# A change to a kernel

A Trainium2 kernel in raw Bass. Each change is traced through the code before it is run; then its result is given, and at the end why.

## The inputs

The reference program's inputs, by name, type and shape:

~~~text
L0_attn_x: float32 [8, 512, 128]
L0_attn_Wq: float32 [128, 128]
L0_attn_bq: float32 [128]
L0_attn_Wk: float32 [128, 128]
L0_attn_bk: float32 [128]
L0_attn_Wv: float32 [128, 128]
L0_attn_bv: float32 [128]
L0_attn_Wp: float32 [128, 128]
L0_attn_bp: float32 [128]
L0_attn_lambda_q1: float32 [8, 1, 8]
L0_attn_lambda_k1: float32 [8, 1, 8]
L0_attn_lambda_q2: float32 [8, 1, 8]
L0_attn_lambda_k2: float32 [8, 1, 8]
L0_ffn_router_weight: float32 [8, 128]
L0_ffn_ff_pre_act_weight: float32 [8, 512, 128]
L0_ffn_gate_weight: float32 [8, 512, 128]
L0_ffn_ff_post_act_weight: float32 [8, 128, 512]
L1_attn_W_K: float32 [16, 64, 128]
L1_attn_W_Q: float32 [16, 64, 128]
L1_attn_W_V: float32 [16, 64, 128]
L1_attn_W_O: float32 [128, 1024]
L1_ffn_router_w: float32 [128, 8]
L1_ffn_router_bias: float32 []
L1_ffn_gate_w: float32 [8, 128, 64]
L1_ffn_up_w: float32 [8, 128, 64]
L1_ffn_down_w: float32 [8, 64, 128]
L1_ffn_s_gate_w: float32 [128, 256]
L1_ffn_s_up_w: float32 [128, 256]
L1_ffn_s_down_w: float32 [256, 128]
~~~

## The kernel

This version passes the check below. Parts that the changes do not touch are left out, as marked.

~~~python
from collections import Counter
import numpy as np
import concourse.bass as bass
from concourse import mybir
from concourse.alu_op_type import AluOpType as ALU
F32 = mybir.dt.float32
F32R = mybir.dt.float32r
BF16 = mybir.dt.bfloat16
I32 = mybir.dt.int32
U32 = mybir.dt.uint32
ACT = mybir.ActivationFunctionType
AX = mybir.AxisListType
NB = 8
NT = 32
E = 8
# ... lines 16 to 49 left out
class Engine:
# ... lines 51 to 53 left out
    def wait_ge(self, sem, value):
        if value > self.seen.get(sem.name, 0):
            self.e.wait_ge(sem, value)
            self.seen[sem.name] = value
class Signal:
    def __init__(self, nc, name, marks, step=1):
        self.sem = nc.alloc_semaphore(name)
# ... lines 61 to 65 left out
    def inc(self, *mark):
        assert self.marks[self.n] == mark, (self.sem.name, self.marks[self.n], mark)
        self.n += 1
        return self.sem, self.step
    def at(self, *mark):
        return self.sem, self.value[mark]
class Chain:
    def __init__(self, nc, name):
        self.sem = nc.alloc_semaphore(name)
        self.n = 0
    def inc(self):
        self.n += 1
        return self.sem, 1
    def last(self):
        return self.sem, self.n
class Load:
    def __init__(self, nc, name):
        self.sem = nc.alloc_semaphore(name)
        self.n = 0
    def inc(self):
        self.n += 1
        return self.sem, 16
    def at(self, n):
        return self.sem, 16 * n
def schedule():
# ... lines 91 to 107 left out
    def route(b):
# ... lines 109 to 121 left out
        fill("chosen", "r", b)
        yield
        fill("choose", "r", b)
        add("ahead", b)
# ... lines 126 to 144 left out
    def beside(b, at):
        Gr, p = 4 * b + at // 4, b - 1
        if at % 4 == 0:
            units = [("shift", Gr + 1)] if Gr + 1 < NG else []
# ... lines 149 to 157 left out
    def behind(b, at):
        Gr, p, n = 4 * b + at // 4, b - 1, b + 2
        if at % 4 == 2 and Gr + 1 < NG:
            add("land", Gr + 1)
        if at % 4 == 3 and Gr + 2 < NG:
            add("parts", Gr + 2)
        if at == 15 and b > 0:
            fill("choose", "r", p)
            add("ahead", p)
        if b + 1 < NB:
            for m, when in enumerate((0, 0, 2, 2, 2, 2, 2, 2)):
                if when == at:
                    add("stack", b + 1, m)
        if n < NB:
            if at in (0, 2):
                add("ln2", "p", n, at // 2)
            if at in (4, 5):
                add("scale", "p", n, at - 4)
            if at == 12:
                add("bias_x", n)
        if b > 0:
            if at in (4, 6):
                add("ln2", "r", p, at // 2 - 2)
# ... lines 181 to 185 left out
            if b == NB - 1:
                if at in (7, 9, 10, 13):
                    add({7: "spans", 9: "lines", 10: "rows_of", 13: "locate"}[at], 0)
                for n, (kind, when) in enumerate(((k, w) for k, w in zip(("weights", "rows") * 4,
                                                                         (11, 11, 12, 12, 13, 14, 15, 15)))):
                    if at == when:
                        add(kind, n // 2)
            if at == 14:
                fill("chosen", "r", p)
        if b > 1:
            if at == 6:
                add("rows_at", p - 1)
            for t, when in enumerate((7, 8, 9, 10) if b == NB - 1 else (8, 10, 12, 14)):
                if at == when:
                    add("scatter", p - 1, t)
        if at in (9, 13):
            add("clear", b, at // 4 - 2)
    add("zero", 0)
    for unit in (("ones_of_v",), ("ln", "p", 0), ("zero_more",), ("apply", "p", 0), ("ln", "p", 1), ("turn", 0),
                 ("apply", "p", 1), ("q", 0), ("low", "q", 0), ("k", 0), ("low", "k", 0), ("lam",), ("turn", 1)):
        add(*unit)
    for m in range(8):
        add("stack", 0, m)
    add("v", 0)
    add("q", 1)
    for m in range(8, 16):
        add("stack", 0, m)
    add("low", "q", 1)
    add("consts")
    for n, more in enumerate(([("k", 1)], [("low", "k", 1)], [("v", 1), ("zero", 1)], [])):
        for unit in quarter(0, n) + more:
            add(*unit)
    add("parts", 0)
    for n in range(4):
        for unit in quarter(1, n):
            add(*unit)
        if n == 0:
            add("shift", 0)
# ... lines 224 to 231 left out
    for Gr in range(NG):
# ... lines 233 to 358 left out
        for part in side:
# ... lines 360 to 385 left out
    for part in side:
# ... lines 387 to 400 left out
        for late, to in ((0, b + 1), (16, b)):
# ... lines 402 to 505 left out
def program(nc, T, out):
# ... lines 507 to 511 left out
    PE, DVE, ACTE, POOL, SP = (Engine(e) for e in (nc.tensor, nc.vector, nc.scalar, nc.gpsimd, nc.sync))
    V, S, G, M, Q = nc.vector, nc.scalar, nc.gpsimd, nc.tensor, nc.sync
    def sb(name, shape, dt=F32):
        return nc.alloc_sbuf_tensor(name, shape, dt)
    def dram(name, shape, dt=F32):
        return nc.dram_tensor(name, shape, dt, kind="Internal").ap()
    def whole(t):
        return t[tuple(slice(None) for _ in t.shape)]
    ar1 = sb("ar1", [128, 16384])
# ... lines 521 to 526 left out
    ar1r, ar2r = all_r[:, 0:16384], all_r[:, 16384:24576]
# ... lines 528 to 544 left out
    ln_sets = [[sb(f"ln_{n}{i}", [128, *d]) for n, d in (("st", (4, 6)), ("mv", (4, 2)), ("ve", (4,)), ("rs", (4,)),
# ... lines 546 to 573 left out
    segm = sb("segm", [128, 256])
    xsT = sb("xsT", [128, 512])
    zrow = sb("zrow", [128, 512])
    wv1, wo1 = sb("wv1", [128, 1024]), sb("wo1", [128, 8, 128])
    gw1, uw1, dw1 = sb("gw1", [128, 768]), sb("uw1", [128, 768]), sb("dw1", [128, 6, 128])
    rt1, rb1 = sb("rt1", [128, E]), sb("rb1", [128, 1])
    nm1, den1, rd1 = (sb(n, [128, 8]) for n in ("nm1", "den1", "rd1"))
    xT4 = sb("xT4", [128, 4096])
    rows_in = [dram(f"rows_in{h}", [E * LIST[h], 128]) for h in range(2)]
    rows_out = [dram(f"rows_out{h}", [ROWS[h] + 1, 128]) for h in range(2)]
    ab = ar1r[:, :].rearrange("p (r s i n) -> p r s i n", r=2, s=2, i=8)
    qst = [ab[:, i, 0] for i in range(2)]
    kst = [ab[:, i, 1] for i in range(2)]
    def zero_rows(i, a):
        return ar1r[64 * a + 32:64 * a + 64, 8192 * i:8192 * i + 8192].bitcast(F32)
    vst = [ar2[:, 2048 * i:2048 * i + 2048].rearrange("p (k h c) -> p k h c", k=4, h=16) for i in range(2)]
    pt = [ar2[:, 4096 + 512 * i:4096 + 512 * i + 512] for i in range(NPT)]
    qkp = [xT4[:, 1024 * i:1024 * i + 1024].rearrange("p (a n) -> p a n", a=2) for i in range(2)]
    res = sb("res", [128, 512])
    mx = [sb(f"mx{i}", [128, 16]) for i in range(2)]
    mp = [sb(f"mp{i}", [128, 4, 8]) for i in range(2)]
    mT = [xT4[0:32, 2048 + 128 * i:2176 + 128 * i] for i in range(2)]
    rden = sb("rden", [128, 4, 4])
    aT = sb("aT", [128, 512])
    dq = [dram(f"dq{i}", [16, 18, 512]) for i in range(2)]
    dk = [dram(f"dk{i}", [16, 24, 512]) for i in range(2)]
    dm = [dram(f"dm{i}", [32, 128]) for i in range(2)]
    bST = [bank[0][:, :], bank[1][:, :], pS[0][:, 0:512]]
    bS, bO = [pS[0][:, 512:1024], pS[1][:, 0:512], pS[1][:, 512:1024]], bank[2]
    wx_at = [ar1[:, 5632:7168], ar2[:, 0:1536], xT4[:, 0:1536], xT4[:, 2304:3840]]
    wx = [t.rearrange("p (m f) -> p m f", m=3) for t in wx_at]
    xe, xe_r = ([a[:, 256 * i:256 * i + 256].rearrange("p (t d) -> p t d", d=128) for i in range(NWS)]
                for a in (ar1, ar1r))
    xeT = [ar1[:, 1024 + 256 * i:1280 + 256 * i] for i in range(2)]
    hT = [[ar1[:, 2048 + 1024 * i + 256 * f:2304 + 1024 * i + 256 * f] for f in range(4)] for i in range(2)]
    sg = [ar1[:, 4096 + 256 * i:4352 + 256 * i] for i in range(4)]
    eo = [ar1[:, n:n + 256] for n in (5120, 5376, 1536, 1792)]
    wx_rows = T["wx"].rearrange("e p m f -> (e p) (m f)")
# ... lines 612 to 617 left out
    v1 = [ar1[:, 4096 * i:4096 * i + 4096].rearrange("p (k f) -> p k f", k=4) for i in range(2)]
    yT = [[ar1[:, 8192 + 1024 * i + 512 * a:8704 + 1024 * i + 512 * a] for a in range(2)] for i in range(2)]
    pr_, pr_r = ([a[:, 10240 + 512 * i:10752 + 512 * i] for i in range(7)] + [c[:, 7680:8192]]
                 for a, c in ((ar1, ar2), (ar1r, ar2r)))
    pT = [ar1[:, 13824:16384], ar2[:, 4096:6656]]
    pT4 = [t.rearrange("p (k n) -> p k n", k=4) for t in pT]
    tbank = [bank[0], bank[1]]
    gw = [ar1[:, 2048 * i:2048 * i + 2048].rearrange("p (c n) -> p c n", c=4) for i in range(2)]
    aa = [ar1[:, 8192 + 3072 * i:11264 + 3072 * i].rearrange("p (c n) -> p c n", c=6) for i in range(2)]
# ... lines 627 to 630 left out
    xin = T["x"].rearrange("(t p) d -> p t d", p=128)
    oview = out.rearrange("(t p) d -> p t d", p=128)
    def B4(b):
        return slice(4 * b, 4 * b + 4)
# ... lines 635 to 664 left out
    def misc_free(*use):
        if use not in misc_before:
            return s_full.sem, 0
# ... lines 668 to 675 left out
    s_zp = Signal(nc, "zero_rows_by_pool", [(0,), (1,)])
    s_za = Signal(nc, "zero_rows_by_act", [(0,), (1,)])
# ... lines 678 to 740 left out
    a_zq, a_st0 = Load(nc, "a_zq"), Load(nc, "a_st_first")
    a_dq, a_dk, a_dm, a_st, a_ones, a_ms = (
# ... lines 743 to 767 left out
    def st_done(b):
        return s_st.at(4 * b + 3, 3, 3)
# ... lines 770 to 775 left out
    def xn_free(stage, b):
        n = xn_users.index((XN[stage], b))
        return s_full.at(*xn_users[n - 1]) if n else (s_full.sem, 0)
# ... lines 779 to 795 left out
    def sync_program():
        def load(sem, dst, src):
            Q.dma_start(dst, src).then_inc(*sem.inc())
        def begin():
            load(a_x[0], x[:, 0:4, :], xin[:, 0:4, :])
            for dst, src in ((w0, "W0"), (bqk, "bqk"), (bvp, "bvp"), (lam, "lam")):
                load(a_w0, whole(dst), T[src])
            for i in range(2):
                load(a_zq, dq[i][:, 16:18, :], T["zeros"].rearrange("h (c n) -> h c n", c=2))
            for b in (1, 2):
                load(a_x[b], x[:, B4(b), :], xin[:, B4(b), :])
        def late(n):
# ... lines 808 to 810 left out
            elif n == 1:
                load(a_rt, rt0[:, :], T["rt0"])
            elif n == 2:
                load(a_cst, cst[:, :], T["cst"])
            else:
                t_, name = ((wv1, "wv1"), (wo1, "wo1"), (gw1, "gw1"), (uw1, "uw1"), (dw1, "dw1"), (rt1, "rt1"),
                            (rb1, "rb1"))[n - 7]
                load(a_w1, whole(t_), T[name])
        def qk_weights(a):
            if a == 0:
                SP.wait_ge(*low_done("k", NB - 1))
            elif a == 1:
                SP.wait_ge(*s_full.at("fin", NG - 1))
            else:
                SP.wait_ge(*s_full.at("at", NB - 4 + a))
            load(a_wqk, wqk[a], T["wqk1"][a])
        def q_rows(b):
            i = b % 2
            if b >= 2:
                SP.wait_ge(*stacked(4 * b - 5))
            SP.wait_ge(*s_hi.at("q", b))
            Q.dma_start(dq[i][:, 0:8, :], qkp[0][:, 0, :]).then_inc(*a_dq[i].inc())
            SP.wait_ge(*low_done("q", b))
            Q.dma_start(dq[i][:, 8:16, :], qkp[0][:, 1, :]).then_inc(*a_dq[i].inc())
        def k_rows(b):
# ... lines 836 to 838 left out
            if b >= 2:
                SP.wait_ge(*stacked(4 * b - 5))
            SP.wait_ge(*s_hi.at("k", b))
            for a in (0, 2):
                Q.dma_start(dk[i][:, 8 * a:8 * a + 8, :], qkp[1][:, 0, :]).then_inc(*a_dk[i].inc())
            SP.wait_ge(*low_done("k", b))
            Q.dma_start(dk[i][:, 8:16, :], qkp[1][:, 1, :]).then_inc(*a_dk[i].inc())
        def shift(Gr):
            i = Gr % 2
            SP.wait_ge(*s_mact.at("shift", Gr))
            if Gr >= 2:
                SP.wait_ge(*a_ms[i].at(2 * (Gr // 2)))
            Q.dma_start(dm[i], mT[i]).then_inc(*a_dm[i].inc())
        def clear(b, half):
            SP.wait_ge(*s_id.at("zrow"))
            h = list_of(b)
            at = 512 * (b - EARLY * h)
            rows = rows_in[h].rearrange("(e n) d -> e n d", e=E)[4 * half:4 * half + 4, at:at + 512, :]
            Q.dma_start(rows.rearrange("e (p r) d -> p e (r d)", p=128),
                        zrow[:, None, :].broadcast_to([128, 4, 512])).then_inc(*a_zero[b].inc())
        def outward(p):
            i, (h, w, n) = p % NEO, PASSES[p]
            at = 128 * rows_col(p)
            SP.wait_ge(*s_eo.at(p))
            Q.dma_start(rows_out[h][at:at + w, :].rearrange("(t p) d -> p t d", p=128),
                        eo[i][:, 0:w].rearrange("p (t d) -> p t d", d=128)).then_inc(*a_eo[i].inc())
        def gates_out(b):
            SP.wait_ge(*s_mact.at("gturn", b))
            Q.dma_start(gd[b].rearrange("e (t n) -> t e n", t=4), gT[b % 2][:, :]).then_inc(*a_gd[b].inc())
        def gates_in(b):
            i = b % 2
            SP.wait_ge(*a_gd[b].at(1))
            if b < 2:
                SP.wait_ge(*s_v.at(8 * (NB - 1) - 1, 3))
            else:
                SP.wait_ge(*s_aw.at(b - 2, 3))
            experts = gd[b].rearrange("(c a) n -> a c n", a=2)
            for a in range(2):
                Q.dma_start(gw[i][64 * a:64 * a + 64, :, :],
                            experts[a][None, :, :].broadcast_to([64, 4, 512])).then_inc(*a_gw[i].inc())
        def down(t):
            if t % 4 == 3:
                b = t // 4
                SP.wait_ge(*s_y.at(t - 1))
                SP.wait_ge(*s_mdve.at("down", t))
                Q.dma_start(oview[:, B4(b), :], x[:, B4(b), :]).then_inc(*a_out[b].inc())
        begin()
        mine = {"late": late, "q": q_rows, "k": k_rows, "shift_": shift, "clear": clear,
                "outward": outward, "wqk": qk_weights, "gturn": gates_out,
                "gates_in": gates_in, "down": down}
        for kind, key in order:
            if kind in mine:
                mine[kind](*key)
        for b in range(NB):
            SP.wait_ge(*a_out[b].at(1))
    def tensor_program():
        def turned(src, use):
            PE.wait_ge(*misc_free(*use))
            PE.wait_ge(*s_id.at("identf"))
            for t, s in enumerate(src[:, 128 * t:128 * t + 128] for t in range(4)):
# ... lines 899 to 903 left out
        def q_rows(b):
# ... lines 905 to 908 left out
        def k_rows(b):
# ... lines 910 to 921 left out
        def lam_():
            PE.wait_ge(*s_nlv.at("dve"))
            PE.wait_ge(*s_id.at("ones"))
            PE.wait_ge(*misc_free("lam"))
            M.matmul(misc[:, 0:1], onesf[0:8, :], lamw[:, 23:24], start=True, stop=True).then_inc(*s_full.inc("lam"))
        def scores(Gr, c):
            b, i, qb, a = Gr // 4, 2 * (Gr % 4) + c // 8, c % 8 // 2, c % 2
            n, rows = s_sc.no[Gr, c], slice(64 * a, 64 * a + 64)
            PE.wait_ge(*stacked(Gr))
            PE.wait_ge(*a_ones[b % 2].at(2))
            if n >= 3:
                PE.wait_ge(*s_mx.at(*s_mx.marks[n - 3]))
            M.matmul(bS[n % 3], qst[b % 2][rows, i, 128 * qb:128 * qb + 128], kst[b % 2][rows, i, :], start=True,
                     stop=True).then_inc(*s_sc.inc(Gr, c))
        def shift(Gr):
            i = Gr % 2
            PE.wait_ge(*s_mp.at(Gr))
            PE.wait_ge(*misc_free("shift", Gr))
            PE.wait_ge(*s_id.at("identf"))
            M.transpose(misc[0:32, 0:128].bitcast(F32R), mp[i][:, :, :].rearrange("p q c -> p (q c)").bitcast(F32R),
                        identr[:, :]).then_inc(*s_full.inc("shift", Gr))
        def exp_(Gr, kb, j):
            b, i, a = Gr // 4, 2 * (Gr % 4) + j // 2, j % 2
            n, rows = s_st.no[Gr, kb, j], slice(64 * a, 64 * a + 64)
            PE.wait_ge(*a_ones[b % 2].at(2))
            PE.wait_ge(*a_ms[Gr % 2].at(2 * (Gr // 2 + 1)))
            if n >= 3:
                PE.wait_ge(*s_ex.at(*s_ex.marks[n - 3]))
            if n == 0:
                PE.wait_ge(*s_kfree.at(0))
            M.matmul(bST[n % 3], kst[b % 2][rows, i, 128 * kb:128 * kb + 128], qst[b % 2][rows, i, :], start=True,
                     stop=True).then_inc(*s_st.inc(Gr, kb, j))
        def pv(Gr, kb, j):
            b, g = Gr // 4, Gr % 4
# ... lines 956 to 964 left out
        def at(b):
            PE.wait_ge(*s_diff.at(b))
            turned(att_r[b % 2], ("at", b))
# ... lines 968 to 990 left out
        def place(b):
            h = list_of(b)
            ahead = rsum[:, 4 * b + h:4 * b + h + 4, :]
# ... lines 994 to 998 left out
            M.matmul(misc[:, 128:160], onesf[:, :], ahead.rearrange("p t e -> p (t e)"), start=False,
# ... lines 1000 to 1042 left out
        def spread(what):
            if what == "more":
                src, use = rs8[:, 8:16], ("more",)
                PE.wait_ge(*s_try.at("more"))
            else:
                src, use = rq[:, 3:6, :].rearrange("p k e -> p (k e)"), ("hit", what)
                PE.wait_ge(*s_try.at(what))
            PE.wait_ge(*misc_free(*use))
            M.matmul(misc[:, 0:src.shape[-1]], onesf[:, :], src, start=True, stop=True).then_inc(*s_full.inc(*use))
# ... lines 1052 to 1073 left out
        def heads(b, r, a):
# ... lines 1075 to 1085 left out
            PE.wait_ge(*misc_free("heads", b, r, a))
            M.matmul(misc[:, :], wqk[2 * a + r // 4][:, 128 * k:128 * k + 128], xnT[b % 2][:, :], start=True,
                     stop=True).then_inc(*s_full.inc("heads", b, r, a))
        def scores1(u):
            b, r, qb = UNITS[u]
            s, w, i = u % 2, 128 * (qb + 1), (8 * b + r) % 2
            if u % 4 == 0:
                PE.wait_ge(*s_mdve.at("heads", b, r, 0))
# ... lines 1094 to 1177 left out
        mine = {"turn": turn, "q": q_rows, "k": k_rows, "v": v_rows, "lam": lam_, "scores": scores, "shift": shift,
# ... lines 1179 to 1183 left out
        for kind, key in order:
            if kind in mine:
                mine[kind](*key)
    c_dve_lam = (nc.alloc_semaphore("lam_min"), 1)
    LN_SET = {"p": 0, "c": 0, "r": 1, "d": 1}
    def scalar_program():
        def turn(b):
# ... lines 1191 to 1193 left out
            S.copy(xnT[b % 2][:, :], misc[:, :]).then_inc(*s_mact.inc("turn", b))
        def q_rows(b):
            ACTE.wait_ge(*s_full.at("q", b))
            if b:
                ACTE.wait_ge(*a_dq[(b - 1) % 2].at(2 * ((b - 1) // 2 + 1)))
            S.activation(qkp[0][:, 0, :].bitcast(F32R), misc[:, :], ACT.Identity,
                         bias=bqk[:, 0:1]).then_inc(*s_hi.inc("q", b))
        def k_rows(b):
            if b == 0:
                ACTE.wait_ge(*s_k0.at(0))
                S.activation(qkp[1][:, 0, :].bitcast(F32R), bank[0][:, :], ACT.Identity,
                             bias=bqk[:, 1:2]).then_inc(*s_hi.inc("k", 0))
                ACTE.wait_ge(*s_hi.at("k", 0))
                for a in (0, 2):
                    S.dma_start(dk[0][:, 8 * a:8 * a + 8, :], qkp[1][:, 0, :]).then_inc(*a_dk[0].inc())
                ACTE.wait_ge(*low_done("k", 0))
                S.dma_start(dk[0][:, 8:16, :], qkp[1][:, 1, :]).then_inc(*a_dk[0].inc())
                return
            ACTE.wait_ge(*s_full.at("k", b))
            ACTE.wait_ge(*a_dk[(b - 1) % 2].at(3 * ((b - 1) // 2 + 1)))
            S.activation(qkp[1][:, 0, :].bitcast(F32R), misc[:, :], ACT.Identity,
                         bias=bqk[:, 1:2]).then_inc(*s_hi.inc("k", b))
        def scale(stage, b, half):
            rstd, nm = ln_sets[LN_SET[stage]][3:5]
            ACTE.wait_ge(*s_rstd.at(stage, b))
            if stage == "p":
                dst = xn
                ACTE.wait_ge(*xn_free("p", b))
            else:
                dst = xs[b % 2]
                if b >= 2:
                    ACTE.wait_ge(*scattered(b - 2))
            for t in (2 * half, 2 * half + 1):
                ins = S.activation(dst[:, t, :], x[:, 4 * b + t, :], ACT.Identity, bias=nm[:, t:t + 1],
                                   scale=rstd[:, t:t + 1])
            if half:
                ins.then_inc(*s_norm_a.inc(stage, b))
        def lam_():
            ACTE.wait_ge(*c_dve_lam)
            S.activation(lamw[:, 20:22], lamw[:, 18:20], ACT.Exp).then_inc(*s_lam.inc("act"))
        def zero(i):
            ACTE.wait_ge(*s_id.at("zrow"))
            S.copy(ar1r[32:64, 8192 * i:8192 * i + 8192].rearrange("p (m n) -> p m n", n=512),
                   zrow[32:64, None, :].broadcast_to([32, 16, 512])).then_inc(*s_za.inc(i))
        def consts():
            ACTE.wait_ge(*s_id.at("zrow"))
            for h in range(2):
                S.dma_start(rows_out[h][ROWS[h]:ROWS[h] + 1, :], zrow[0:1, 0:128]).then_inc(*a_zr.inc())
        def shift(Gr):
            i = Gr % 2
            ACTE.wait_ge(*s_full.at("shift", Gr))
            if Gr >= 2:
                ACTE.wait_ge(*a_dm[i].at(Gr // 2))
            S.copy(mT[i], misc[0:32, 0:128]).then_inc(*s_mact.inc("shift", Gr))
        def exp_(Gr, kb, j):
            n = s_st.no[Gr, kb, j]
            ACTE.wait_ge(*s_st.at(Gr, kb, j))
            S.activation(pt[n % NPT], bST[n % 3], ACT.Exp, scale=QK_SCALE).then_inc(*s_ex.inc(Gr, kb, j))
        def take(Gr):
# ... lines 1253 to 1255 left out
            S.copy(oT[:, :], bO[:, :]).then_inc(*s_oT.inc(Gr))
        def at(b):
            ACTE.wait_ge(*s_full.at("at", b))
            if b:
                ACTE.wait_ge(*s_full.at("op", b - 1))
            S.copy(aT[:, :], misc[:, :]).then_inc(*s_mact.inc("at", b))
        def rturn(b):
# ... lines 1263 to 1265 left out
            S.copy(xsT[:, :], misc[:, :]).then_inc(*s_mact.inc("rturn", b))
        def logits(stage, b):
            ACTE.wait_ge(*s_mdve.at("logits", stage, b))
            S.activation(rd[:, B4(b), :], rd[:, B4(b), :], ACT.Exp).then_inc(*s_lexp.inc(stage, b))
        def place(b):
            ACTE.wait_ge(*s_full.at("place", b))
            S.copy(flat(rpos, b), misc[:, 128:160]).then_inc(*s_mact.inc("place", b))
        def xturn(p):
# ... lines 1274 to 1277 left out
            S.copy(xeT[p % 2][:, 0:w], row_bank[:, 0:w]).then_inc(*s_xeT.inc(p))
        def hidden(p, f):
            w = PASSES[p][1]
            ACTE.wait_ge(*s_hid.at(p, f))
            S.activation(sg[f][:, 0:w], pg[f][:, 256:256 + w], ACT.Silu).then_inc(*s_silu.inc(p, f))
        def outward(p):
# ... lines 1284 to 1287 left out
            S.copy(eo[p % NEO][:, 0:w], po[i][:, 0:w]).then_inc(*s_eo.inc(p))
        def turn1(b):
# ... lines 1290 to 1295 left out
            S.copy(xnT[b % 2][:, :], misc[:, :]).then_inc(*s_mact.inc("turn1", b))
        def v1_(b, t, n):
# ... lines 1298 to 1306 left out
            if b == 0:
                ACTE.wait_ge(*s_b2.at(0, t, 1))
                S.copy(o, bank[2][:, :]).then_inc(*s_b2_taken.inc(0, t, 1))
            else:
                ACTE.wait_ge(*s_full.at("v1", b, t, n))
                S.copy(o, misc[:, :]).then_inc(*s_mact.inc("v1", b, t, n))
        def heads(b, r, a):
# ... lines 1314 to 1318 left out
            S.copy(yT[n % 2][1], bank[2][:, :]).then_inc(*s_key_taken.inc(b, r, 1))
# ... lines 1320 to 1335 left out
        def values(pair, kb):
# ... lines 1337 to 1339 left out
            S.copy(zT[:, pair % 8, :], bank[2][:, :]).then_inc(*s_z.inc(pair, 3))
        def rturn1(b):
            ACTE.wait_ge(*s_full.at("rturn1", b))
            S.copy(xT4[:, 512 * b:512 * b + 512], misc[:, :]).then_inc(*s_mact.inc("rturn1", b))
        def gturn(b):
# ... lines 1345 to 1347 left out
            S.copy(gT[b % 2][:, :], misc[0:32, 0:128]).then_inc(*s_mact.inc("gturn", b))
        def gate(b, c):
# ... lines 1350 to 1353 left out
            S.activation(sr[n % 3], gu[n % 3][0], ACT.Silu).then_inc(*s_gs.inc(b, c))
        mine = {"turn_": turn, "q": q_rows, "k": k_rows, "scale": scale, "lam": lam_, "zero": zero, "consts": consts,
# ... lines 1356 to 1362 left out
    def vector_program():
# ... lines 1364 to 1386 left out
        def ln(stage, b):
            ln_tiles(stage, b, range(4))
        def ln2(stage, b, half):
            ln_tiles(stage, b, range(2 * half, 2 * half + 2))
        def apply(stage, b):
            mv, rstd = ln_sets[LN_SET[stage]][1], ln_sets[LN_SET[stage]][3]
            DVE.wait_ge(*s_rstd.at(stage, b))
            if stage in "pc":
                dst = xn
                DVE.wait_ge(*xn_free(stage, b))
            elif stage == "r":
                dst = xs[b % 2]
                if b >= 2:
                    DVE.wait_ge(*scattered(b - 2))
            else:
                dst = xs[0]
# ... lines 1403 to 1448 left out
        def consts():
# ... lines 1450 to 1507 left out
        def chosen(stage, b):
# ... lines 1509 to 1526 left out
        def rows_at(b):
            for n, src in enumerate((rg, rq)):
                DVE.wait_ge(*s_pick.at(b, n))
                V.tensor_reduce(r32[n][:, B4(b)], src[:, B4(b), :], AX.X, ALU.add).then_inc(*s_red.inc(b, n))
# ... lines 1531 to 1536 left out
        def table(h):
            n_all, pieces, pairs, made, left = counts_of(h)
# ... lines 1539 to 1550 left out
            V.tensor_reduce(pairs, steps[:, :, 1:many:2], AX.X, ALU.add).then_inc(*c_dve.inc())
            after()
            V.scalar_tensor_tensor(left, pairs, -2.0, pieces, ALU.mult, ALU.add).then_inc(*c_dve.inc())
# ... lines 1554 to 1559 left out
        def spans(h):
            n_all, pieces, pairs, made, left = counts_of(h)
# ... lines 1562 to 1564 left out
            V.tensor_tensor_scan(end[:, 0], segm[:, 1:9], pairs, 0.0, ALU.mult, ALU.add).then_inc(*c_dve.inc())
            after()
            V.tensor_tensor(base[:, 0], end[:, 0], pairs, ALU.subtract).then_inc(*c_dve.inc())
# ... lines 1568 to 1757 left out
        def heads(b, r, a):
# ... lines 1759 to 1761 left out
            DVE.wait_ge(*s_full.at("heads", b, r, a))
            if n >= 2:
                DVE.wait_ge(*s_s1.at(4 * (n - 2) + 3, 1))
            V.tensor_copy(yT[n % 2][a], misc[:, :]).then_inc(*s_mdve.inc("heads", b, r, a))
# ... lines 1766 to 1814 left out
        mine = {"ln": ln, "ln2": ln2, "apply": apply, "ones_of_v": ones_of_v, "low": low,
                "v_": v_rows, "lam": lam_, "consts": consts,
                "scores": scores, "fin_": fin, "diff": diff, "op_": op, "logits_": logits, "likely": likely,
                "bias": bias, "top": top, "chosen": chosen, "place_": place, "rows_at": rows_at, "table_": table,
                "spans": spans, "lines": lines, "rows_of": rows_of, "locate": locate, "hidden": hidden, "weigh": weigh, "try": try_, "count": count,
                "hit": hit_, "over": over_, "more": more, "tied": tied, "keep": keep, "back": back, "share": share, "combine": combine,
                "v1": v1_, "heads": heads, "soft": soft, "norm": norm, "turnp": turnp, "op1": op1,
                "weigh1": weigh1, "gate": gate, "down": down}
        for kind, key in order:
            if kind in mine:
                mine[kind](*key)
    def pool_program():
        def after():
            POOL.wait_ge(*c_pool.last())
        def begin():
            G.memset(identf[:, :], 0.0).then_inc(*s_id.inc("zero_id"))
            G.memset(onesf[:, :], 1.0).then_inc(*s_id.inc("ones"))
            G.memset(mhalf[:, :], -0.5).then_inc(*s_id.inc("half"))
            POOL.wait_ge(*s_id.at("zero_id"))
            G.affine_select(out=identr[:, :], in_=identr[:, :], compare_op=ALU.not_equal, fill=1.0, base=0,
                            pattern=[[-1, 128]], channel_multiplier=1).then_inc(*s_id.inc("identf"))
        def ones(i):
            POOL.wait_ge(*s_za.at(i))
            POOL.wait_ge(*s_zp.at(i))
            for a in range(2):
                G.dma_start(kst[i][64 * a + 32:64 * a + 34, :, :],
                            T["ones"].bitcast(F32R).rearrange("p (i n) -> p i n", i=8)).then_inc(*a_ones[i].inc())
        def zero(i):
            if i == 0:
                POOL.wait_ge(*s_id.at("identf"))
                G.memset(zrow[:, :], 0.0).then_inc(*s_id.inc("zrow"))
                POOL.wait_ge(*s_id.at("zrow"))
                G.memset(zero_rows(0, 1)[:, 0:4096], 0.0).then_inc(*c_pool.inc())
        def zero_more():
            POOL.wait_ge(*s_rstd.at("p", 0))
            G.memset(zero_rows(0, 1)[:, 4096:8192], 0.0).then_inc(*s_zp.inc(0))
            ones(0)
        def consts():
            G.memset(maskf[:, :], 0.0).then_inc(*s_id.inc("mask0"))
            POOL.wait_ge(*s_id.at("mask0"))
            G.affine_select(out=maskf[:, 384:512], in_=maskf[:, 384:512], compare_op=ALU.is_ge, fill=NEG, base=0,
                            pattern=[[-1, 128]], channel_multiplier=1).then_inc(*s_id.inc("mask"))
            G.affine_select(out=ustrict[:, :], in_=onesf[:, :], compare_op=ALU.is_gt, fill=0.0, base=0,
                            pattern=[[1, 128]], channel_multiplier=-1).then_inc(*s_id.inc("ustrict"))
            G.memset(warm[:, :], 0.0).then_inc(*s_id.inc("warm"))
            POOL.wait_ge(*s_id.at("warm"))
            G.memset(zero_rows(1, 1), 0.0).then_inc(*s_zp.inc(1))
            POOL.wait_ge(*s_zp.at(1))
        def ln(stage, b):
# ... lines 1864 to 1868 left out
            G.tensor_scalar(ve[:, :], mv[:, :, 1], LN_EPS, None, ALU.add).then_inc(*c_pool.inc())
            after()
            by_act = (stage, b) in s_norm_a.value
            ins = G.tensor_tensor(rstd[:, :], ve[:, :], mhalf[:, 0:4], ALU.pow)
            ins.then_inc(*(c_pool.inc() if by_act else s_rstd.inc(stage, b)))
            if by_act:
                after()
                G.tensor_tensor(ve[:, :], mv[:, :, 0], rstd[:, :], ALU.mult).then_inc(*c_pool.inc())
                after()
                G.tensor_scalar(nm[:, :], ve[:, :], -1.0, None, ALU.mult).then_inc(*s_rstd.inc(stage, b))
        def ln2(stage, b, half):
            if half:
                ln(stage, b)
        def bias_x(b):
            POOL.wait_ge(*normed("p", b))
            POOL.wait_ge(*a_w0.at(4))
            G.tensor_tensor(x[:, B4(b), :], x[:, B4(b), :], bvp[:, 1, :][:, None, :].broadcast_to([128, 4, 128]),
                            ALU.add).then_inc(*s_xb.inc(b))
        def stack(b, m):
            i, part, m = b % 2, m // 8, m % 8
            a, n = m // 2 % 2, m % 2
            sem, pairs = (a_st0, slice(0, 2)) if b == 0 and part == 0 else (a_st[i], slice(0 if b else 2, 8))
            if b >= 2:
                POOL.wait_ge(*st_done(b - 2))
            else:
                POOL.wait_ge(*s_za.at(b))
                POOL.wait_ge(*s_zp.at(b))
            if m < 4:
                POOL.wait_ge(*a_dq[i].at(2 * (b // 2 + 1)))
                POOL.wait_ge(*a_zq.at(2))
                dst, src, rows, of_ = qst[i], dq[i], 18 if n else 16, 0
            else:
                POOL.wait_ge(*a_dk[i].at(3 * (b // 2 + 1)))
                dst, src, rows, of_ = kst[i], dk[i], 16, 8 * n
            heads = src.bitcast(F32R).rearrange("(i a) c n -> a c i n", a=2)
            G.dma_start(dst[64 * a + 16 * n:64 * a + 16 * n + rows, pairs, :],
                        heads[a][of_:of_ + rows, pairs, :]).then_inc(*sem.inc())
        def parts(Gr):
            i = Gr % 2
            mv_ = mx[i][:, :].rearrange("p (j q) -> p q j", j=4)
            POOL.wait_ge(*s_mx.at(Gr, 14))
            if Gr >= 2:
                POOL.wait_ge(*s_full.at("shift", Gr - 2))
            G.tensor_copy(mp[i][:, :, 0:4].bitcast(F32R), mv_).then_inc(*c_pool.inc())
            after()
            G.tensor_tensor(mp[i][:, :, 4:8].bitcast(F32R), mv_, mp[i][:, :, 0:4],
                            ALU.subtract).then_inc(*s_mp.inc(Gr))
        def land(Gr):
            b, g, i = Gr // 4, Gr % 4, Gr % 2
            POOL.wait_ge(*a_dm[i].at(Gr // 2 + 1))
            if b >= 2:
                POOL.wait_ge(*st_done(b - 2))
            heads = dm[i].bitcast(F32R).rearrange("(q c i a) n -> a c i q n", q=4, c=2, a=2)
            for a in range(2):
                G.dma_start(qst[b % 2][64 * a + 32:64 * a + 34, 2 * g:2 * g + 2, :]
                            .rearrange("c i (q n) -> c i q n", q=4), heads[a]).then_inc(*a_ms[i].inc())
        def chosen(stage, b):
            B, K = B4(b), (2 if stage == "r" else 4)
            POOL.wait_ge(*s_eq.at(stage, b))
            G.tensor_tensor(rpx[:, B, :], rpx[:, B, :], over(r32[3], b), ALU.add).then_inc(*c_pool.inc())
            after()
            G.tensor_scalar(rpx[:, B, :], rpx[:, B, :], K + 0.5, None, ALU.is_lt).then_inc(*c_pool.inc())
            after()
            G.tensor_tensor(rq[:, B, :], rpx[:, B, :], rq[:, B, :], ALU.mult).then_inc(*c_pool.inc())
            after()
            G.tensor_tensor(rsel[:, B, :], rg[:, B, :], rq[:, B, :], ALU.add).then_inc(*s_sel.inc(stage, b))
        def ahead(b):
# ... lines 1936 to 1939 left out
            for t in range(4):
                if t:
                    after()
                ins = G.tensor_tensor(sums[:, t + 1, :], sums[:, t, :], rsel[:, 4 * b + t, :], ALU.add)
                ins.then_inc(*(c_pool.inc() if t < 3 else s_sum.inc(b)))
        def place(b):
# ... lines 1946 to 1950 left out
            G.tensor_tensor(rd[:, B, :], rpos[:, B, :], c_list[h][:, None, :].broadcast_to([128, 4, E]),
                            ALU.add).then_inc(*c_pool.inc())
            after()
            G.tensor_tensor(rg[:, B, :], rf0[:, B, :], rd[:, B, :], ALU.mult).then_inc(*s_pick.inc(b, 0))
            G.tensor_tensor(rq[:, B, :], rf1[:, B, :], rd[:, B, :], ALU.mult).then_inc(*s_pick.inc(b, 1))
        def rows_at(b):
            for n in range(2):
                POOL.wait_ge(*s_red.at(b, n))
                ins = G.tensor_scalar(sidx[n][:, B4(b)], r32[n][:, B4(b)], 0.0, None, ALU.add)
            ins.then_inc(*s_sidx.inc(b))
        def scatter(b, t):
# ... lines 1962 to 1965 left out
            for n in range(2):
                G.indirect_dma_start(
                    rows_in[h], bass.IndirectOffsetOnAxis(ap=sidx[n][:, 4 * b + t:4 * b + t + 1], axis=0),
                    xs[b % 2][:, t, :], None).then_inc(*a_sc[sc_ring(b)].inc())
        def rows(p):
# ... lines 1971 to 1976 left out
            else:
                POOL.wait_ge(*st_done(NB - 2))
            at = rows_col(p)
            for j in range(w // 128):
                G.indirect_dma_start(
                    xe[i][:, j, :], None, rows_in[h],
                    bass.IndirectOffsetOnAxis(ap=ridx[h][:, at + j:at + j + 1], axis=0)).then_inc(*a_xe[i].inc())
        def weights(p):
# ... lines 1985 to 1988 left out
            else:
                POOL.wait_ge(*pv_done(NB - 2))
                POOL.wait_ge(*st_done(NB - 2))
                POOL.wait_ge(*a_dq[1].at(2 * (NB // 2)))
                POOL.wait_ge(*a_dk[1].at(3 * (NB // 2)))
            G.indirect_dma_start(
                wx_at[i], None, wx_rows,
                bass.IndirectOffsetOnAxis(ap=widx[h][:, n:n + 1], axis=0)).then_inc(*a_wx[i].inc())
        def fetch(b, t, n):
# ... lines 1998 to 2006 left out
            G.indirect_dma_start(
# ... lines 2008 to 2010 left out
        def norm(u):
            w, c = 128 * (UNITS[u][2] + 1), 2 * (u % 4)
            POOL.wait_ge(*s_r1.at(u))
            for a in range(2):
                p = pr_[(2 * u + a) % NP][:, 0:w]
                G.tensor_scalar(p, p, rd1[:, c + a:c + a + 1], 1.0, ALU.mult, ALU.mult).then_inc(*s_p1.inc(u, a))
        def gate(b, c):
            if c >= 4:
                return
            POOL.wait_ge(*a_gw[b % 2].at(2 * (b // 2 + 1)))
            POOL.wait_ge(*s_gm.at(b, c))
            G.tensor_tensor(aa[b % 2][:, c, :], aa[b % 2][:, c, :], gw[b % 2][:, c, :],
                            ALU.mult).then_inc(*s_aw.inc(b, c))
        begin()
        mine = {"ln_": ln, "ln2": ln2, "bias_x": bias_x, "zero": zero, "zero_more": zero_more, "consts": consts, "ones": ones, "stack": stack, "parts": parts,
                "land": land, "choose": chosen, "ahead": ahead,
                "pick": place, "number": rows_at, "scatter": scatter, "rows": rows, "weights": weights,
                "fetch": fetch, "norm": norm, "gate": gate}
        for kind, key in order:
            if kind in mine:
                mine[kind](*key)
    sync_program()
    tensor_program()
    scalar_program()
    vector_program()
    pool_program()
def layout(inputs):
# ... lines 2038 to 2041 left out
    r["W0"] = c(np.stack([f["L0_attn_W" + n].T for n in "qkvp"], axis=1))
    r["bqk"] = c(np.stack([f["L0_attn_bq"], f["L0_attn_bk"]], axis=1))
    r["bvp"] = c(np.broadcast_to(np.stack([f["L0_attn_bv"], f["L0_attn_bp"]])[None], (128, 2, 128)))
    r["lam"] = c(np.stack([f["L0_attn_lambda_" + n][:, 0, :] for n in ("q1", "k1", "q2", "k2")], axis=1))
    r["rt0"] = c(f["L0_ffn_router_weight"].T)
    r["wx"] = c(np.stack([f["L0_ffn_ff_pre_act_weight"].transpose(0, 2, 1), f["L0_ffn_gate_weight"].transpose(0, 2, 1),
                          f["L0_ffn_ff_post_act_weight"].reshape(8, 128, 4, 128).transpose(0, 3, 2, 1)
                          .reshape(8, 128, 512)], axis=2))
    r["wqk1"] = c(np.concatenate([f["L1_attn_W_" + n].reshape(1024, 128).T.reshape(128, 2, 512).transpose(1, 0, 2)
                                  for n in "QK"]))
    r["wv1"] = c(f["L1_attn_W_V"].reshape(1024, 128).T)
    r["wo1"] = c(f["L1_attn_W_O"].T.reshape(8, 128, 128).transpose(1, 0, 2))
# ... lines 2054 to 2057 left out
    r["ones"] = np.ones((2, 4096), np.float32)
# ... lines 2059 to 2071 left out
def kernel(**inputs):
# ... lines 2073 to 2076 left out
    T = {n: nc.dram_tensor("in_" + n, a.shape, mybir.dt.from_np(a.dtype), kind="ExternalInput").ap()
         for n, a in arrays.items()}
    out = nc.dram_tensor("out", (4096, 128), F32, kind="ExternalOutput").ap()
    program(nc, T, out)
    r = run_bass_kernel_spmd(nc, [{"in_" + n: a for n, a in arrays.items()}], core_ids=[0])
    return r.results[0]["out"].reshape(8, 512, 128)
~~~

## The check

Each version is built for the chip and then run in the instruction-level simulator with its race detector on. The run must end, and the outputs must be finite and agree with the reference within bounds. A version can fail by a data race, a semaphore race, a deadlock, NaN or inf, wrong values, a read of memory that it has not written, or a refusal by the build. The simulator fills memory that was never written with NaN and refuses most reads of bytes that still belong to an earlier tile. The race detector takes semaphore waits and drains, with what follows from them, as order. Queue order serves between TensorE's matmuls and transposes, except in the row-tile case below; on another engine it does not order a compute instruction's write after an earlier compute instruction's read, whatever the distance. It also counts as data races, when nothing orders them, two engines on one PSUM bank and 32-partition quadrant, reads included; two matmuls from different row tiles of one tiling mode into one bank and quadrant; and two Pool instructions in which different Q7 cores both read or both write the same 16 partitions, the cores being counted from each operand's start partition. A wait on an engine's compute instruction covers its earlier compute instructions. Most reads of SBUF or PSUM bytes last written under another tensor's name are refused, padding included.

## Change 1, to the kernel above

~~~diff
--- before.py
+++ after.py
@@ -581,11 +581,10 @@
     xT4 = sb("xT4", [128, 4096])
     rows_in = [dram(f"rows_in{h}", [E * LIST[h], 128]) for h in range(2)]
     rows_out = [dram(f"rows_out{h}", [ROWS[h] + 1, 128]) for h in range(2)]
-    ab = ar1r[:, :].rearrange("p (r s i n) -> p r s i n", r=2, s=2, i=8)
-    qst = [ab[:, i, 0] for i in range(2)]
-    kst = [ab[:, i, 1] for i in range(2)]
+    (q_to, k_to), (qst, kst) = [[[ab[:, i, n] for i in range(2)] for n in range(2)] for ab in
+                                (a[:, :].rearrange("p (r s i n) -> p r s i n", r=2, s=2, i=8) for a in (ar1, ar1r))]
     def zero_rows(i, a):
-        return ar1r[64 * a + 32:64 * a + 64, 8192 * i:8192 * i + 8192].bitcast(F32)
+        return ar1[64 * a + 32:64 * a + 64, 8192 * i:8192 * i + 8192]
     vst = [ar2[:, 2048 * i:2048 * i + 2048].rearrange("p (k h c) -> p k h c", k=4, h=16) for i in range(2)]
     pt = [ar2[:, 4096 + 512 * i:4096 + 512 * i + 512] for i in range(NPT)]
     qkp = [xT4[:, 1024 * i:1024 * i + 1024].rearrange("p (a n) -> p a n", a=2) for i in range(2)]
@@ -849,6 +848,34 @@
             if Gr >= 2:
                 SP.wait_ge(*a_ms[i].at(2 * (Gr // 2)))
             Q.dma_start(dm[i], mT[i]).then_inc(*a_dm[i].inc())
+        def stack(b, m):
+            i, part, m = b % 2, m // 8, m % 8
+            a, n = m // 2 % 2, m % 2
+            sem, pairs = (a_st0, slice(0, 2)) if b == 0 and part == 0 else (a_st[i], slice(0 if b else 2, 8))
+            if b >= 2:
+                SP.wait_ge(*st_done(b - 2))
+            else:
+                SP.wait_ge(*s_za.at(b))
+                SP.wait_ge(*s_zp.at(b))
+            if m < 4:
+                SP.wait_ge(*a_dq[i].at(2 * (b // 2 + 1)))
+                SP.wait_ge(*a_zq.at(2))
+                dst, src, rows, of_ = q_to[i], dq[i], 18 if n else 16, 0
+            else:
+                SP.wait_ge(*a_dk[i].at(3 * (b // 2 + 1)))
+                dst, src, rows, of_ = k_to[i], dk[i], 16, 8 * n
+            heads = src.rearrange("(i a) c n -> a c i n", a=2)
+            Q.dma_start(dst[64 * a + 16 * n:64 * a + 16 * n + rows, pairs, :],
+                        heads[a][of_:of_ + rows, pairs, :]).then_inc(*sem.inc())
+        def land(Gr):
+            b, g, i = Gr // 4, Gr % 4, Gr % 2
+            SP.wait_ge(*a_dm[i].at(Gr // 2 + 1))
+            if b >= 2:
+                SP.wait_ge(*st_done(b - 2))
+            heads = dm[i].rearrange("(q c i a) n -> a c i q n", q=4, c=2, a=2)
+            for a in range(2):
+                Q.dma_start(q_to[b % 2][64 * a + 32:64 * a + 34, 2 * g:2 * g + 2, :]
+                            .rearrange("c i (q n) -> c i q n", q=4), heads[a]).then_inc(*a_ms[i].inc())
         def clear(b, half):
             SP.wait_ge(*s_id.at("zrow"))
             h = list_of(b)
@@ -883,7 +910,7 @@
                 SP.wait_ge(*s_mdve.at("down", t))
                 Q.dma_start(oview[:, B4(b), :], x[:, B4(b), :]).then_inc(*a_out[b].inc())
         begin()
-        mine = {"late": late, "q": q_rows, "k": k_rows, "shift_": shift, "clear": clear,
+        mine = {"late": late, "stack": stack, "land": land, "q": q_rows, "k": k_rows, "shift_": shift, "clear": clear,
                 "outward": outward, "wqk": qk_weights, "gturn": gates_out,
                 "gates_in": gates_in, "down": down}
         for kind, key in order:
@@ -929,6 +956,8 @@
             n, rows = s_sc.no[Gr, c], slice(64 * a, 64 * a + 64)
             PE.wait_ge(*stacked(Gr))
             PE.wait_ge(*a_ones[b % 2].at(2))
+            PE.wait_ge(*s_za.at(b % 2))
+            PE.wait_ge(*s_zp.at(b % 2))
             if n >= 3:
                 PE.wait_ge(*s_mx.at(*s_mx.marks[n - 3]))
             M.matmul(bS[n % 3], qst[b % 2][rows, i, 128 * qb:128 * qb + 128], kst[b % 2][rows, i, :], start=True,
@@ -944,6 +973,8 @@
             b, i, a = Gr // 4, 2 * (Gr % 4) + j // 2, j % 2
             n, rows = s_st.no[Gr, kb, j], slice(64 * a, 64 * a + 64)
             PE.wait_ge(*a_ones[b % 2].at(2))
+            PE.wait_ge(*s_za.at(b % 2))
+            PE.wait_ge(*s_zp.at(b % 2))
             PE.wait_ge(*a_ms[Gr % 2].at(2 * (Gr // 2 + 1)))
             if n >= 3:
                 PE.wait_ge(*s_ex.at(*s_ex.marks[n - 3]))
@@ -1233,7 +1264,7 @@
             S.activation(lamw[:, 20:22], lamw[:, 18:20], ACT.Exp).then_inc(*s_lam.inc("act"))
         def zero(i):
             ACTE.wait_ge(*s_id.at("zrow"))
-            S.copy(ar1r[32:64, 8192 * i:8192 * i + 8192].rearrange("p (m n) -> p m n", n=512),
+            S.copy(zero_rows(i, 0).rearrange("p (m n) -> p m n", n=512),
                    zrow[32:64, None, :].broadcast_to([32, 16, 512])).then_inc(*s_za.inc(i))
         def consts():
             ACTE.wait_ge(*s_id.at("zrow"))
@@ -1837,8 +1868,8 @@
             POOL.wait_ge(*s_za.at(i))
             POOL.wait_ge(*s_zp.at(i))
             for a in range(2):
-                G.dma_start(kst[i][64 * a + 32:64 * a + 34, :, :],
-                            T["ones"].bitcast(F32R).rearrange("p (i n) -> p i n", i=8)).then_inc(*a_ones[i].inc())
+                G.dma_start(k_to[i][64 * a + 32:64 * a + 34, :, :],
+                            T["ones"].rearrange("p (i n) -> p i n", i=8)).then_inc(*a_ones[i].inc())
         def zero(i):
             if i == 0:
                 POOL.wait_ge(*s_id.at("identf"))
@@ -1884,25 +1915,6 @@
             POOL.wait_ge(*a_w0.at(4))
             G.tensor_tensor(x[:, B4(b), :], x[:, B4(b), :], bvp[:, 1, :][:, None, :].broadcast_to([128, 4, 128]),
                             ALU.add).then_inc(*s_xb.inc(b))
-        def stack(b, m):
-            i, part, m = b % 2, m // 8, m % 8
-            a, n = m // 2 % 2, m % 2
-            sem, pairs = (a_st0, slice(0, 2)) if b == 0 and part == 0 else (a_st[i], slice(0 if b else 2, 8))
-            if b >= 2:
-                POOL.wait_ge(*st_done(b - 2))
-            else:
-                POOL.wait_ge(*s_za.at(b))
-                POOL.wait_ge(*s_zp.at(b))
-            if m < 4:
-                POOL.wait_ge(*a_dq[i].at(2 * (b // 2 + 1)))
-                POOL.wait_ge(*a_zq.at(2))
-                dst, src, rows, of_ = qst[i], dq[i], 18 if n else 16, 0
-            else:
-                POOL.wait_ge(*a_dk[i].at(3 * (b // 2 + 1)))
-                dst, src, rows, of_ = kst[i], dk[i], 16, 8 * n
-            heads = src.bitcast(F32R).rearrange("(i a) c n -> a c i n", a=2)
-            G.dma_start(dst[64 * a + 16 * n:64 * a + 16 * n + rows, pairs, :],
-                        heads[a][of_:of_ + rows, pairs, :]).then_inc(*sem.inc())
         def parts(Gr):
             i = Gr % 2
             mv_ = mx[i][:, :].rearrange("p (j q) -> p q j", j=4)
@@ -1913,15 +1925,6 @@
             after()
             G.tensor_tensor(mp[i][:, :, 4:8].bitcast(F32R), mv_, mp[i][:, :, 0:4],
                             ALU.subtract).then_inc(*s_mp.inc(Gr))
-        def land(Gr):
-            b, g, i = Gr // 4, Gr % 4, Gr % 2
-            POOL.wait_ge(*a_dm[i].at(Gr // 2 + 1))
-            if b >= 2:
-                POOL.wait_ge(*st_done(b - 2))
-            heads = dm[i].bitcast(F32R).rearrange("(q c i a) n -> a c i q n", q=4, c=2, a=2)
-            for a in range(2):
-                G.dma_start(qst[b % 2][64 * a + 32:64 * a + 34, 2 * g:2 * g + 2, :]
-                            .rearrange("c i (q n) -> c i q n", q=4), heads[a]).then_inc(*a_ms[i].inc())
         def chosen(stage, b):
             B, K = B4(b), (2 if stage == "r" else 4)
             POOL.wait_ge(*s_eq.at(stage, b))
@@ -2022,8 +2025,8 @@
             G.tensor_tensor(aa[b % 2][:, c, :], aa[b % 2][:, c, :], gw[b % 2][:, c, :],
                             ALU.mult).then_inc(*s_aw.inc(b, c))
         begin()
-        mine = {"ln_": ln, "ln2": ln2, "bias_x": bias_x, "zero": zero, "zero_more": zero_more, "consts": consts, "ones": ones, "stack": stack, "parts": parts,
-                "land": land, "choose": chosen, "ahead": ahead,
+        mine = {"ln_": ln, "ln2": ln2, "bias_x": bias_x, "zero": zero, "zero_more": zero_more, "consts": consts, "ones": ones, "parts": parts,
+                "choose": chosen, "ahead": ahead,
                 "pick": place, "number": rows_at, "scatter": scatter, "rows": rows, "weights": weights,
                 "fetch": fetch, "norm": norm, "gate": gate}
         for kind, key in order:
~~~

### Trace

1. The hunks, in order.
- Views: `q_to`/`k_to` are float32 views of `ar1`. `qst`/`kst` stay views of `ar1r`. `zero_rows` becomes a slice of `ar1`.
- SP gains `stack` and `land`, writing `q_to`/`k_to` from `dq`, `dk`, `dm` and incrementing `a_st0`, `a_st`, `a_ms`; both names enter its `mine`.
- PE `scores` and `exp_` gain waits on `s_za` and `s_zp`.
- ACT `zero` writes `zero_rows(i, 0)`.
- Pool `ones` writes `k_to` without the F32R bitcast.
- Pool loses `stack` and `land`, with their waits on `st_done`, `s_za`, `s_zp`, `a_dq`, `a_zq`, `a_dk`, `a_dm`, and their `mine` entries.

2. Views. The comprehension runs `ab` over (ar1, ar1r), then n over 0, 1, then i. The first result unpacks as (q_to, k_to), each a list of two, and the second as (qst, kst). `ab[:, i, n]` matches the old `ab[:, i, 0]` and `ab[:, i, 1]`. Row r is 8192 columns, s is 4096, and i by n is 8 by 512, so q set 1 starts at column 8192 and k set 1 at 12288 in both views. The addresses agree because `ar1r` is `all_r[:, 0:16384]`; the construction of `all_r` is left out.

3. Is a DMA on SP legal here? The Trainium skill's DMA page says a float32r destination always casts and a cast needs SWDGE. The moved copies have a float32 source, `src.rearrange(...)` without a bitcast, and a float32 destination in `ar1`. No cast remains, and `ones` likewise copies float32 to float32. The bytes are those the float32r copies carried, already rounded by `qkp[...].bitcast(F32R)` at the high half.

4. Does reading under `ar1r` what was written under `ar1` trip the name rule or a check on float32r producers? The old kernel wrote these bytes as F32R, except the Pool memset through a F32 bitcast. The new one writes every producer under `ar1`: stack, land, ones, both zeroing halves. The kernel also keeps paired views over the same bytes, `xe, xe_r` and `pr_, pr_r`; `rows` fills `xe` under `ar1`, and `norm` writes `pr_` under `ar1` (its last slot under `ar2`). The readers of `xe_r` and `pr_r` are left out, as is the definition of `all_r`. The pairs indicate that such a split is arranged for, but this stays the least visible point.

5. Access patterns. Stack with n=0 writes partitions 64a to 64a+15. With n=1 and q it writes 64a+16 to 64a+33, 18 rows, from `heads[a][0:18]`. For k it takes 16 rows from `8 * n`. Dimension 0 steps partitions and the last run is 512 elements. Land writes two partitions, `c i q n` = 2, 2, 4, 128, from `dm`, 32 = 4·2·2·2 rows. Descriptor counts stay in the tens or low hundreds, far from 65,535. The zero copy is 32 partitions by 16 by 512 on both sides.

6. WAW on rows 32 and 33 of q. Stack writes zeros there (dq rows 16:18), later land writes the maxima. HWDGE order on SP does not order these two writes. The chain is: `land` waits `a_dm[i].at(Gr // 2 + 1)`, SP `shift` waited `s_mact`, ACT waited `s_full` of the transpose, PE waited `s_mp.at(Gr)`, Pool `parts` waited `s_mx.at(Gr, 14)`, and those scores waited `stacked(Gr)`. So the stack of those pairs has landed and its scores have read the zeros. For Gr=0 this goes through a_st0, pairs 0:2, and land(0) writes pairs 0:2. For Gr=1, pairs 2:4 belong to `a_st[0]`. The definition of `stacked` is left out but unchanged.

7. WAW with the zero rows: stack waits `s_za.at(b)` and `s_zp.at(b)` for b=0 and 1 on SP itself. For b=2, set 0 is reused after `st_done(0)`, PE's last exp matmul of batch 0, whose wait covers the earlier PE reads and the stack and land waits before them. The ones rows of k, 64a+32 and 64a+33, are not touched by the k stacks, which end at 64a+31.

8. PE waits: `s_za.at(b % 2)` for b=0 to 7 names marks (0,) and (1,), both present. Zero 1 is added with `("v", 1), ("zero", 1)` in the prologue and Pool `consts` increments `s_zp` (1,) earlier in the order. Neither waits for scores of batch 1, and scores of batch 0 need only mark 0. `a_ones` already implied both, so no cycle is added.

9. Semaphore counts. `a_ms[0]`: land(0) brings 32, land(2) 64. `exp_` of Gr=2 waits for 2·2 = 4 transfers, 64. Could land(2) fill for land(0)? Shift(2) on SP first waits `a_ms[0].at(2)`, so no. `a_st[i]` for batch b+2 starts only after `st_done(b)`, and the waits are for full counts. Moving to another issuing engine leaves one issuer per semaphore.

10. Deadlock on SP, since blocking waits now sit among its own producers. Stack(0, 0..7) waits `a_dq[0].at(2)`, issued by SP `q` 0, which stands earlier in the list, and `a_dk[0].at(3)`, issued by ACT in `k_rows(0)`. `s_zp` 0 needs `zero_more`, also earlier, after `s_rstd` p,0, whose input x batch 0 SP loaded in `begin`. Then `q` 1 is issued, then stack(0, 8..15). `k` 1 waits `low_done("k", 1)`, on DVE behind `quarter(0, 0)` and `quarter(0, 1)`; of SP's own copies those scores need only the ones behind a_st0, already issued.

11. Middle trip: stack(b+1) is placed at at=0 and at=2 of batch b. For b=1 it waits `st_done(0)`, `a_dq[0].at(4)`, `a_dk[0].at(6)`. Batch 0's exps belong to groups 0 to 3, finished in the order before group 4's step 0. The transfers come from SP `q` 2 and `k` 2; their places in `beside` are left out. Were they after the stack, SP would wait on itself. Pool previously blocked at that same place before `parts`, so an early placement fits. `q_rows(2)` waits `stacked(3)`, from stack(0), far earlier.

12. Land(Gr+1) at at%4 == 2 needs SP's own `shift_` of Gr+1. The unit `("shift", Gr + 1)` is in `beside` at at%4 == 0, two steps earlier. Where `shift_` is emitted is left out, as is land(0) after `("shift", 0)`. The printed spacing puts the producer first. The last trip, Gr+1 = 31, is the same. Stack ends at b=7, with st_done(5) met at batch 6 step 0.

13. Removed Pool waits: who leaned on them? `weights` names `pv_done`, `st_done`, `a_dq[1]`, `a_dk[1]` itself. One branch of `rows` names `st_done(NB - 2)`. `parts` carries `s_mx` and the shift two groups back, which frees `mp[i]`. `bias_x` carries `normed`. The first branches of `weights`, `rows` and the head of `ln` are left out, so a wait formerly implied cannot be excluded there.

14. SP's other work behind the new waits (`late`, `clear`, `outward`) is delayed but not made circular on the printed lines: each new wait is met by earlier items of the list. `down` and `gates_in` come after all stacks.

15. Weighing. The riskiest new access is PE's float32r read of `qst`/`kst` after SP's float32 writes; order is closed by `PE.wait_ge(*stacked(Gr))` and the `a_ms` wait. A self-wait of SP at `land` or `stack` would be the first fault if the hidden places were unfavourable, then a refusal over the split names. Neither follows from printed lines, so the forecast is that the version passes.

Verdict before the run: it passes the check (chance of passing: 75 in 100).

### Result

The version read memory that it had not written, or went out of bounds.

~~~text
RuntimeError: Attempt to read data for sbuf tensor all_r_49 (id: 14) accessed memory that's potentially conflicting with
  - ar1 (line 515, 
~~~

## Trying a fix

The message refuses a read of `all_r_49` (id 14) because bytes conflict with `ar1`; line 515 is the `return` of `sb`, where that tensor is allocated, and the text is cut after it. Change 1 made `q_to`, `k_to` and `zero_rows` views of `ar1`, so the zeroing, `ones`, `stack` and `land` write under that name. PE `scores` and `exp_` still read `qst` and `kst`, views of `ar1r`, which is `all_r[:, 0:16384]`. Waits cannot cure a name. Step 4 left this point open. A repair can put every producer under the readers' tensor while the SP copies stay float32 to float32. Float32 bitcasts of `ar1r` do both at the definitions. The ACT zeroing, which wrote float32r before, gets that dtype back.

~~~diff
--- before.py
+++ after.py
@@ -583,7 +583,8 @@
     rows_out = [dram(f"rows_out{h}", [ROWS[h] + 1, 128]) for h in range(2)]
     (q_to, k_to), (qst, kst) = [[[ab[:, i, n] for i in range(2)] for n in range(2)] for ab in
-                                (a[:, :].rearrange("p (r s i n) -> p r s i n", r=2, s=2, i=8) for a in (ar1, ar1r))]
+                                (a.rearrange("p (r s i n) -> p r s i n", r=2, s=2, i=8)
+                                 for a in (ar1r[:, :].bitcast(F32), ar1r[:, :]))]
     def zero_rows(i, a):
-        return ar1[64 * a + 32:64 * a + 64, 8192 * i:8192 * i + 8192]
+        return ar1r[64 * a + 32:64 * a + 64, 8192 * i:8192 * i + 8192].bitcast(F32)
     vst = [ar2[:, 2048 * i:2048 * i + 2048].rearrange("p (k h c) -> p k h c", k=4, h=16) for i in range(2)]
     pt = [ar2[:, 4096 + 512 * i:4096 + 512 * i + 512] for i in range(NPT)]
@@ -1265,5 +1266,5 @@
         def zero(i):
             ACTE.wait_ge(*s_id.at("zrow"))
-            S.copy(zero_rows(i, 0).rearrange("p (m n) -> p m n", n=512),
+            S.copy(zero_rows(i, 0).bitcast(F32R).rearrange("p (m n) -> p m n", n=512),
                    zrow[32:64, None, :].broadcast_to([32, 16, 512])).then_inc(*s_za.inc(i))
         def consts():
~~~

All producers of the stacked rows now write under `all_r`, the name PE reads, and the DMAs on SP still see float32 on both sides, so no cast arises. Addresses, counts and space are unchanged. The main risk is a build check that wants float32r producers for float32r matmul operands: the old float32 memset passed, a float32 DMA is untried. A hidden wait formerly implied by Pool's `stack` may also show as a race. Chance of passing: 62 in 100.

The patched version was refused by the build.

~~~text
DOES NOT COMPILE: [INTERNAL_ERROR] [NCC_INLA001] Unhandled exception with message: === BIR verification failed ===
Reason: Instruction output is consumed by FP32r matmult I-631 but is not rounded to FP32r
Instruction: I-19902
Opcode: DMACopy
Instruction Source: (DMACopy: I-19902)Source Kernel "kernel:"File "kernel.py",line 1872
Output index: 0
Argument AP:
Access Pattern: [[27648,2],[1,4096]]
Offset: 888832
Memory Location: {all_r_49}@SB<0,16512>(128x110592)#Internal DebugInfo: <all_r_49||[128, 27648]>
[cut]
~~~

### A second try, on top of the first

The run shows that the first patch fell short: no name conflict appears before a new refusal by the build. The DMA at line 1872, `ones`, writes float32 into `all_r_49` at offset 888832, that is 32 × 27648 + 4096, partition 32 of k set 0, and the build objects that this output is consumed by the FP32r matmult I-631 but is not rounded. The rest is cut. The copies in `stack` and `land` are float32 on both sides too. A float32r destination would be a cast, which SP may not issue, as the Trainium skill's page "DMA: Bandwidth & Descriptors" states. So the reader has to change: `scores` and `exp_` must take float32 operands. Views of `ar1` serve writers and readers alike, and keep float32 copies out of `all_r`, whose columns `pr_r` shares. The two zeroing views follow.

~~~diff
--- before.py
+++ after.py
@@ -582,9 +582,9 @@
     rows_in = [dram(f"rows_in{h}", [E * LIST[h], 128]) for h in range(2)]
     rows_out = [dram(f"rows_out{h}", [ROWS[h] + 1, 128]) for h in range(2)]
-    (q_to, k_to), (qst, kst) = [[[ab[:, i, n] for i in range(2)] for n in range(2)] for ab in
-                                (a.rearrange("p (r s i n) -> p r s i n", r=2, s=2, i=8)
-                                 for a in (ar1r[:, :].bitcast(F32), ar1r[:, :]))]
+    ab = ar1[:, :].rearrange("p (r s i n) -> p r s i n", r=2, s=2, i=8)
+    qst = q_to = [ab[:, i, 0] for i in range(2)]
+    kst = k_to = [ab[:, i, 1] for i in range(2)]
     def zero_rows(i, a):
-        return ar1r[64 * a + 32:64 * a + 64, 8192 * i:8192 * i + 8192].bitcast(F32)
+        return ar1[64 * a + 32:64 * a + 64, 8192 * i:8192 * i + 8192]
     vst = [ar2[:, 2048 * i:2048 * i + 2048].rearrange("p (k h c) -> p k h c", k=4, h=16) for i in range(2)]
     pt = [ar2[:, 4096 + 512 * i:4096 + 512 * i + 512] for i in range(NPT)]
@@ -1266,5 +1266,5 @@
         def zero(i):
             ACTE.wait_ge(*s_id.at("zrow"))
-            S.copy(zero_rows(i, 0).bitcast(F32R).rearrange("p (m n) -> p m n", n=512),
+            S.copy(zero_rows(i, 0).rearrange("p (m n) -> p m n", n=512),
                    zrow[32:64, None, :].broadcast_to([32, 16, 512])).then_inc(*s_za.inc(i))
         def consts():
~~~

Every printed producer and reader of these rows now uses `ar1` in float32, so neither the name rule nor the rounding rule applies. Products of the same bytes in float32 should stay within the bounds, and the waits before each bank's reuse are unchanged. What remains is a left-out reader of the old views, a wait that another Pool unit had leaned on, or an SP self-wait at a left-out place in the order. Chance of passing: 77 in 100.

The patched version passed the check.

The pass confirms that the `ar1` views with float32 operands satisfy both rules, and that no order is missing for this check; it was not run on a chip. The build stopped the first patch before simulation, so that patch left the name cure untested. The second patch gives up the float32r products of `scores` and `exp_`. "So the reader has to change" is too strong: a rounding copy into the float32r tensor on a compute engine, after the DMA has landed, could meet both rules too (not tried).

## Why change 1 failed

The deciding rule is stated with the check: most reads of SBUF or PSUM bytes last written under another tensor's name are refused. Before the change, the zeroing, `ones`, `stack` and `land` wrote through `ar1r`, the name that PE reads. The build's refusal gives a second rule: a DMA like `ones`, from a kernel input into a tensor that a float32r matmul reads, must write float32r. The old copies met it with float32r on both sides, on Pool.

On a chip the same bytes sit at the same addresses. The values that the old copies carried were already rounded, or are 0 and 1, so the uncast copy moves equal bits. On the printed lines only the checker objects; no chip run shows it (not run).

The trace in hindsight. Step 4 reached the right place and asked the right question, then dropped it with "The pairs indicate that such a split is arranged for". That is an inference from the passing code; two views being defined does not show that bytes written through one are read through the other. Step 4 itself listed every new producer as `ar1`, against an unchanged reader, and the old `zero_rows` took float32 by `.bitcast(F32)` of `ar1r`, which kept the name.

Step 15 repeated the error: it ranked "a refusal over the split names" second and said it did not follow from printed lines. It did follow from them. The self-wait of SP that it ranked first did not occur: the patched version, with `stack` and `land` still on SP, passed. Step 4 also asked about "a check on float32r producers". That check exists, and it met the first patch, which brought float32 DMAs under the float32r tensor. The order and semaphore counts of steps 6 to 9 stand.

To carry over. When a change redirects writes to another tensor over the same bytes, or changes their dtype, as here from float32r to float32 to let SP issue the DMA, list for each reader the tensor name of its last writer and the dtype that the reader demands of it. Under this check equal addresses and a correct wait are not enough.
